# A change to a kernel

A Trainium2 kernel in raw Bass. Each change is traced through the code before it is run; then its result is given, and at the end why.

## The inputs

The reference program's inputs, by name, type and shape:

~~~text
x: float32 [12500, 256]
src: int32 [200000]
dst: int32 [200000]
L0_gnn_W: float32 [256, 512]
L0_gnn_b: float32 [256]
L0_ffn_router_w: float32 [8, 256]
L0_ffn_w1: float32 [8, 256, 256]
L0_ffn_b1: float32 [8, 256]
L0_ffn_w2: float32 [8, 256, 256]
L0_ffn_b2: float32 [8, 256]
~~~

## The kernel

This version passes the check below. Parts that the changes do not touch are left out, as marked.

~~~python
import concourse.bass as bass
from concourse import mybir
from concourse.alu_op_type import AluOpType as ALU
from contextlib import ExitStack
P = 128
N = 12500
D = 256
E = 8
EDGES = 200000
T = (N + P - 1) // P
TAIL = N - (T - 1) * P
NP = T * P
CH = 125
NCH = EDGES // CH
GC = 32
NG = NCH // GC
BITS = 7
EXP0 = 16
POW0 = 4 * 6
GA = 4
H1, H2 = 4, 25
TP = H1 * H2
assert TP >= T
KEY = 16384
B = 7
NB = T // B
XT = 512
XB = XT // P
RB = 14
R = 1 << RB
assert R >= NP + XT
NT = (2 * NP + E * (XT - 1)) // XT
assert NT % 2 == 0
DUMMY = NT - 2 * NP // XT
ROWS = E * R + DUMMY * XT
SCALE = 64.0
EPS = 1e-5
class Count:
    def __init__(self, eng, sem):
        self.eng, self.sem, self.base, self.n = eng, sem, 0, 0
    def start(self, base):
        self.base, self.n = base, 0
    def done(self, instruction):
        instruction.then_inc(self.sem, 1)
        self.n += 1
    def settle(self):
        self.eng.wait_ge(self.sem, self.base + self.n)
def gnn_moe(nc, x, src_cols, edge_rows, wg, bg, rw, w1, b1, w2, b2, out):
    f32, f16, bf16, i32, u16, u8 = (mybir.dt.float32, mybir.dt.float16, mybir.dt.bfloat16, mybir.dt.int32, mybir.dt.uint16,
                               mybir.dt.uint8)
    ACT = mybir.ActivationFunctionType
    AX = mybir.AxisListType
    ds = bass.ds
    SIZE = {f32: 4, i32: 4, f16: 2, bf16: 2, u16: 2}
    agg_rows = nc.dram_tensor("agg_rows", [NP + P, D], f32).ap()
    tok_rows = nc.dram_tensor("tok_rows", [ROWS, 2 * D], f16).ap()
    y_rows = nc.dram_tensor("y_rows", [NT * XT, D], f32).ap()
    ctx = ExitStack()
    with ctx:
        def sb(name, shape, dt):
            return ctx.enter_context(nc.sbuf_tensor(name, shape, dt))
        def sem(name):
            return ctx.enter_context(nc.semaphore(name))
        xs = sb("xs", [P, T, D], f32)
        w1s = sb("w1s", [P, 2, E, 2, D], f16)
        w2s = sb("w2s", [P, 2, E, 2, D], f16)
        wgs = sb("wgs", [P, 2, 2, 2 * D], f16)
        rws = sb("rws", [P, 2, E], f32)
        b1s = sb("b1s", [P, E, 2], f32)
        bgs = sb("bgs", [P, D], f32)
# ... lines 71 to 77 left out
        base8 = sb("base8", [P, E], f32)
        one8 = sb("one8", [P, 1], f32)
        zcol = sb("zcol", [P, 1], f32)
# ... lines 81 to 83 left out
        gat = sb("gat", [P, T], i32)
        slots = sb("slots", [P, 2, T], i32)
        comb = sb("comb", [P, 2, T], f32)
        cnt = sb("cnt", [P, E], f32)
        tab = sb("tab", [P, 2, NT], i32)
        x32 = sb("x32", [P, 2, D], f32)
        pow2 = sb("pow2", [P, NG], i32)
        kcode = sb("kcode", [P, CH], f32)[:, :]
        tri = sb("tri", [P, P], bf16)[:, :]
        ones = sb("ones", [P, P], bf16)[:, :]
        rank = sb("rank", [P, E], f32)[:, :]
        eoff = sb("eoff", [P, E], f32)[:, :]
        zero8 = sb("zero8", [P, E], f32)[:, :]
        msk = sb("msk", [P, B + 1, E], bf16)[:, :, :]
        zt = sb("zt", [P, 1, 2 * D], f16)
        zrow = sb("zrow", [P, E], i32)
        nt8 = sb("nt8", [P, E], i32)[:, :]
        ntf = sb("ntf", [P, E], f32)[:, :]
        cend = sb("cend", [P, E], f32)[:, :]
        jidx = sb("jidx", [P, NT], f32)[:, :]
        tej = sb("tej", [P, NT], f32)[:, :]
        tst = sb("tst", [P, NT], f32)[:, :]
        start = sb("start", [P, E], f32)[:, :]
        yidx = sb("yidx", [P, 2, 2, B], i32)
        arena_bytes = 60000
        arena = sb("arena", [P, arena_bytes], u8)
        class Arena:
            def __init__(self):
                self.at = 0
            def take(self, shape, dt):
                n = SIZE[dt]
                for s in shape[1:]:
                    n *= s
                a = arena[0:shape[0], self.at:self.at + n].bitcast(dt)
                self.at += (n + 31) // 32 * 32
                assert self.at <= arena_bytes, self.at
                names = "abcd"[:len(shape) - 1]
                if len(names) > 1:
                    a = a.rearrange(f"p ({' '.join(names)}) -> p {' '.join(names)}",
                                    **{k: s for k, s in zip(names, shape[1:])})
                return a
        one = Arena()
# ... lines 126 to 129 left out
        prep.at = one.at
# ... lines 131 to 139 left out
        iota = one.take([P, P, 2], bf16)
# ... lines 141 to 144 left out
        sf = one.take([P, 2, D], f32)
        wst = one.take([P, 2, D], f32)
        onesh = one.take([P, P], f16)
        brow = one.take([P, D], f16)
        bpart = xn[0:1, :, :].rearrange("p a d -> p (a d)").bitcast(f16)[:, 0:3 * D].rearrange("p (n d) -> p n d", d=D)
        brest = pb[0:1, 0, :]
        two = Arena()
        er = two.take([P, 2, B, 2 * CH], i32)
        two.at = max(two.at, 33000)
# ... lines 154 to 174 left out
        four = Arena()
# ... lines 176 to 179 left out
        hl = four.take([P, 2, 2, XT], f16)
        yb = four.take([P, 2, XB, D], f32)
        four.at = (max(three.at, four.at) + 31) // 32 * 32
        tge = four.take([P, NT, E], f32)
        which = four.take([P, 2 * T], i32)
        whichf = four.take([P, 2 * T], f32)
        chosen = four.take([P, 2 * T, E], f32)
        b2s = four.take([P, E, D], f32)
        five = Arena()
        yg = five.take([P, 2, 2, B, D], f32)
        bank = [ctx.enter_context(nc.psum_tensor(f"bank{i}", [P, 512], f32)) for i in range(8)]
        s_src, s_small, s_wg = sem("s_src"), sem("s_small"), sem("s_wg")
        s_x = [sem(f"s_x{i}") for i in range(NB // 2)]
# ... lines 193 to 196 left out
        passed, turn = sem("passed"), sem("turn")
# ... lines 198 to 209 left out
        consts3_ready = sem("consts3_ready")
# ... lines 211 to 219 left out
        zrow_ready, zeros_stored, dummies_stored = sem("zrow_ready"), sem("zeros_stored"), sem("dummies_stored")
        tab_ready, zt_ready = sem("tab_ready"), sem("zt_ready")
        xd_full = [sem("xd_full0"), sem("xd_full1")]
        xt4_ready, xt4_hi, xt4_lo, h_ready, gelu_ready, hh_ready, hl_ready, y_ready, y_taken = (
            sem(n) for n in ("xt4_ready", "xt4_hi", "xt4_lo", "h_ready", "gelu_ready", "hh_ready", "hl_ready",
                             "y_ready", "y_taken"))
        y_stored = [sem("y_stored0"), sem("y_stored1")]
        experts_done, yidx_ready = sem("experts_done"), sem("yidx_ready")
        yg_full = [sem("yg_full0"), sem("yg_full1")]
        out_ready, s_out = sem("out_ready"), sem("s_out")
        block = ctx.enter_context(nc.Block())
        x_chunk = T // len(s_x)
        def tokens(a, t, n):
            return a[ds(t * P, n * P), :].rearrange("(s p) d -> p s d", p=P)
        @block.sync
        def _(sp):
            sp.dma_start(srcs, src_cols).then_inc(s_src, 16)
            sp.dma_start(bgs[:, :], bg.rearrange("(a d) -> a d", a=1).broadcast_to([P, D])).then_inc(s_small, 16)
            sp.dma_start(rws[:, :, :].rearrange("p a e -> p (a e)"), rw).then_inc(s_small, 16)
            sp.dma_start(b1s[:, :, :].rearrange("p a e -> p (a e)"), b1).then_inc(s_small, 16)
            sp.dma_start(wgf, wg).then_inc(s_wg, 16)
            for c in range(len(s_x)):
                n = x_chunk if c < len(s_x) - 1 else x_chunk - 1
                sp.dma_start(xs[:, c * x_chunk:c * x_chunk + n, :], tokens(x, c * x_chunk, n)).then_inc(s_x[c], 16)
            sp.wait_ge(zeroed, 1)
            sp.dma_start(xs[0:TAIL, T - 1, :], x[(T - 1) * P:N, :]).then_inc(s_x[-1], 16)
            sp.wait_ge(s_small, 48)
            sp.dma_start(agg_rows[NP:NP + P, :], bgs[:, :]).then_inc(s_brow, 16)
            sp.wait_ge(zt_ready, 1)
            for j in range(DUMMY):
                sp.dma_start(tok_rows[E * R + j * XT:E * R + (j + 1) * XT, :].rearrange("(h p) d -> p h d", p=P),
                             zt[:, :, :].broadcast_to([P, XB, 2 * D])).then_inc(dummies_stored, 16)
            sp.wait_ge(brow_zeroed, 1)
            sp.wait_ge(bparts_ready, 1)
            for n in range(3):
# ... lines 255 to 258 left out
            def store_agg(i):
                for k in range(2):
                    sp.wait_ge(agg_copied, 2 * i + k + 1)
                    sp.dma_start(agg_rows[ds((2 * i + k) * P, P), :], pb[:, k, :]).then_inc(agg_stored[k], 16)
            def store_and_load(i, c, w, e):
                store_agg(i)
                sp.wait_ge(w_prep, i + 1)
                load_weight(w, e, c)
# ... lines 267 to 275 left out
                    store_and_load(2 * E + 2 * e + c, c, w2, e + 1)
            with sp.Fori(4 * E - 2, T // 2) as i:
                store_agg(i)
            sp.wait_ge(zrow_ready, 1)
            sp.dma_start(b2s.rearrange("p a e -> p (a e)"),
                         b2.rearrange("e d -> (e d)").rearrange("(a n) -> a n", a=1).broadcast_to([P, E * D])
                         ).then_inc(s_b2, 16)
            for e in range(E):
                row = sp.value_load(zrow[0:1, e:e + 1], min_val=0, max_val=E * R - XT)
                sp.dma_start(tok_rows[ds(row, XT), :].rearrange("(h p) d -> p h d", p=P),
                             zt[:, :, :].broadcast_to([P, XB, 2 * D])).then_inc(zeros_stored, 16)
            sp.wait_ge(zeros_stored, 16 * E)
            sp.wait_ge(dummies_stored, 16 * DUMMY)
            for k in range(2):
                sp.wait_ge(scattered[k], 16 * 2 * B * (NB // 2))
            sp.wait_ge(tab_ready, 1)
            def load_tile(j, k):
                row = sp.value_load(tab[0:1, 1, ds(j, 1)], min_val=0, max_val=ROWS - XT)
                sp.dma_start(xd[:, k, :, :],
                             tok_rows[ds(row, XT), :].rearrange("(h p) d -> p h d", p=P)).then_inc(xd_full[k], 16)
            def store_tile(j, k):
                sp.wait_ge(y_taken, j + 1)
                sp.dma_start(y_rows[ds(j * XT, XT), :].rearrange("(h p) d -> p h d", p=P),
                             yb[:, k, :, :]).then_inc(y_stored[k], 16)
            for j in range(2):
                load_tile(j, j)
            for j in range(2):
                sp.wait_ge(xt4_ready, j + 1)
                load_tile(j + 2, j)
            with sp.Fori(0, NT // 2 - 2) as i:
                for k in range(2):
                    sp.wait_ge(xt4_ready, 2 * i + k + 3)
                    load_tile(2 * i + k + 4, k)
                    store_tile(2 * i + k, k)
            for j in range(NT - 4, NT):
                store_tile(j, j % 2)
            for k in range(2):
                sp.wait_ge(y_stored[k], 16 * (NT // 2))
            sp.sem_inc(experts_done, 1)
            with sp.Fori(0, NB - 1) as b:
                sp.wait_ge(out_ready, b + 1)
                sp.dma_start(tokens(out, b * B, B), xs[:, ds(b * B, B), :]).then_inc(s_out, 16)
            sp.wait_ge(out_ready, NB)
            sp.dma_start(tokens(out, (NB - 1) * B, B - 1), xs[:, (NB - 1) * B:T - 1, :]).then_inc(s_out, 16)
            sp.dma_start(out[(T - 1) * P:N, :], xs[0:TAIL, T - 1, :]).then_inc(s_out, 16)
            sp.wait_ge(s_out, 16 * (NB + 1))
        @block.gpsimd
        def _(pool):
            did = Count(pool, pool_done)
            gp = nc.gpsimd
            gp.iota(iota, [[1, P], [0, 2]], 0, 0, allow_small_or_imprecise_dtypes=True).then_inc(iota_ready, 1)
            gp.memset(brow, 0.0).then_inc(brow_zeroed, 1)
            for j in range(GC):
                gp.memset(weigh[:, j // 2, :, j % 2], 2.0 ** (BITS * j + EXP0 - 127)).then_inc(iota_ready, 1)
            gp.memset(zt[:, :, :], 0.0).then_inc(zt_ready, 1)
            gp.memset(onesh, 1.0).then_inc(consts_ready, 1)
            did.done(gp.iota(pow2[:, :].bitcast(f32), [[1, NG]], POW0 // 4, 0, allow_small_or_imprecise_dtypes=True))
            gp.memset(xs[:, T - 1, :], 0.0).then_inc(zeroed, 1)
            gp.memset(one8[:, :], 1.0).then_inc(consts_ready, 1)
            gp.memset(zcol[:, :], 0.0).then_inc(consts_ready, 1)
            gp.memset(eps[:, :], EPS).then_inc(iota_ready, 1)
            gp.iota(nid[:, :], [[P, T]], 0, 1, allow_small_or_imprecise_dtypes=True).then_inc(consts_ready, 1)
            did.done(gp.memset(ident[:, :], 0.0))
            did.done(gp.memset(identh[:, :], 0.0))
            did.settle()
            gp.tensor_scalar(pow2[:, :], pow2[:, :].bitcast(f32), float(4 << 23), None, ALU.mult).then_inc(consts_ready, 1)
            for m in (ident, identh):
                gp.affine_select(out=m[:, :], in_=m[:, :], compare_op=ALU.not_equal, fill=1.0, base=0,
                                 pattern=[[-1, P]], channel_multiplier=1).then_inc(consts_ready, 1)
            def prepare_weight(ws, e, m, c, base):
                did.start(base)
                pool.wait_ge(s_wst[c], 16 * m + 16)
                pool.sem_inc(turn, 1)
                did.done(gp.tensor_scalar(wst[:, c, :], wst[:, c, :], SCALE, None, ALU.mult))
# ... lines 350 to 352 left out
                did.settle()
                gp.tensor_tensor(low, wst[:, c, :], high, ALU.subtract).then_inc(w_prep, 1)
            def low_tokens(i, first):
                for k in range(2):
                    pool.wait_ge(x32_ready, 2 * i + k + 1)
                    if not first:
                        pool.wait_ge(g_ready, 2 * i + k - 1)
                    gp.tensor_tensor(xl[:, k, :], x32[:, k, :], xh[:, k, :], ALU.subtract).then_inc(xl_ready, 1)
            def add_self(i):
                for k in range(2):
                    pool.wait_ge(self_copied, 2 * i + k + 1)
                    xt_ = xs[:, ds(2 * i + k, 1), :].rearrange("p a d -> p (a d)")
                    gp.tensor_tensor(xt_, xt_, sf[:, k, :], ALU.add).then_inc(self_added, 1)
            gp.iota(kcode, [[KEY, CH]], KEY, 0, allow_small_or_imprecise_dtypes=True).then_inc(consts3_ready, 1)
            did.done(gp.memset(tri, 1.0))
            gp.memset(ones, 1.0).then_inc(consts3_ready, 1)
            gp.memset(msk, 0.0).then_inc(consts3_ready, 1)
            gp.memset(zero8, 0.0).then_inc(consts3_ready, 1)
            gp.iota(rank, [[-1, E]], E, 0, allow_small_or_imprecise_dtypes=True).then_inc(consts3_ready, 1)
            gp.iota(eoff, [[R, E]], 0, 0, allow_small_or_imprecise_dtypes=True).then_inc(consts3_ready, 1)
            did.settle()
            gp.affine_select(out=tri, in_=tri, compare_op=ALU.is_gt, fill=0.0, base=0,
                             pattern=[[1, P]], channel_multiplier=-1).then_inc(consts3_ready, 1)
            pool.wait_ge(s_small, 48)
            low_tokens(0, True)
            before_w = did.n
# ... lines 379 to 388 left out
            def gather_edges(b, k):
                pool.wait_ge(cid_ready, b + 2)
                pool.sem_inc(turn, 1)
                for s in range(B):
                    gp.indirect_dma_start(er[:, k, s, :], None, edge_rows,
                                          bass.IndirectOffsetOnAxis(cst[:, k, s:s + 1], 0)).then_inc(er_full[k], 16)
            for i in range(T // 2 - 3, T // 2 - 1):
                gather_edges(i - (T // 2 - 3), i - (T // 2 - 3))
# ... lines 397 to 399 left out
            with pool.Fori(1, NB // 2) as i:
                for k in range(2):
                    gather_edges(2 * i + k, k)
            pool.wait_ge(gat_ready, 1)
            for k in range(2):
                pool.wait_ge(agg_stored[k], 16 * (T // 2))
            pool.wait_ge(s_brow, 16)
            def gather_agg(b, k):
                pool.wait_ge(pidx_ready, b + 1)
                pool.sem_inc(turn, 1)
                for s in range(B):
                    gp.indirect_dma_start(pg[:, k, s, :], None, agg_rows,
                                          bass.IndirectOffsetOnAxis(pidx[:, k, s:s + 1], 0)).then_inc(pg_full[k], 16)
            def scatter_tokens(b, k):
                pool.wait_ge(sidx_ready, b + 1)
                pool.sem_inc(turn, 1)
                for s in range(B):
                    for r in range(2):
                        gp.indirect_dma_start(tok_rows, bass.IndirectOffsetOnAxis(sidx[:, k, r, s:s + 1], 0),
                                              thl[:, k, s, :], None).then_inc(scattered[k], 16)
            gather_agg(0, 0)
            gather_agg(1, 1)
# ... lines 422 to 424 left out
                    scatter_tokens(2 * i + k, k)
            for k in range(2):
                scatter_tokens(NB - 2 + k, k)
            pool.wait_ge(experts_done, 1)
            def gather_results(b, k):
                pool.wait_ge(yidx_ready, b + 1)
                pool.sem_inc(turn, 1)
                for s in range(B):
                    for r in range(2):
                        gp.indirect_dma_start(yg[:, k, r, s, :], None, y_rows,
                                              bass.IndirectOffsetOnAxis(yidx[:, k, r, s:s + 1], 0)
                                              ).then_inc(yg_full[k], 16)
            with pool.Fori(0, NB // 2) as i:
                for k in range(2):
                    gather_results(2 * i + k, k)
        @block.scalar
        def _(act):
            sc = nc.scalar
# ... lines 443 to 446 left out
            SA = GA - 1
# ... lines 448 to 461 left out
            def take_transposed(i, first):
                for k in range(2):
                    act.wait_ge(xt_ready, 2 * i + k + 1)
                    sc.activation(xh[:, k, :], bank[k][:, 0:D], ACT.Copy).then_inc(xh_ready, 1)
                    if not first:
                        act.wait_ge(xl_ready, 2 * i + k - 1)
                    sc.activation(x32[:, k, :], bank[k][:, 0:D], ACT.Copy).then_inc(x32_ready, 1)
            def take_products(i, k, first):
                act.wait_ge(g_ready, 2 * i + k + 1)
# ... lines 471 to 475 left out
                sc.activation(sf[:, k, :], bank[2 + k][:, 0:D], ACT.Copy, scale=1.0 / SCALE).then_inc(self_copied, 1)
            def pair_step(i, first, ahead, group):
                take_products(i, 0, first)
                if ahead:
# ... lines 480 to 519 left out
            def take_tokens(j, k, first):
                act.wait_ge(xt4_ready, j + 1)
                if not first:
                    act.wait_ge(h_ready, j - 1)
                sc.activation(xT[:, k, 0, :, :].rearrange("p a b -> p (a b)"),
                              bank[0][:, :].bitcast(f16)[:, 0:2 * XT], ACT.Copy).then_inc(xt4_hi, 1)
# ... lines 526 to 534 left out
            def step_of_two(i, first):
                for k in range(2):
                    take_tokens(2 * i + k + 2, k, False)
                    hidden(2 * i + k + 1, 1 - k, first and k == 0)
# ... lines 539 to 647 left out
            def expert_of(j):
                return pe.value_load(tab[0:1, 0, ds(j, 1)], min_val=0, max_val=E - 1)
# ... lines 650 to 677 left out
            def step_of_two(i, first):
                e = [expert_of(2 * i), expert_of(2 * i + 1), expert_of(2 * i + 2)]
                for k in range(2):
                    j = 2 * i + k
                    tile_in(i + 1, k, j + 2, False)
                    tile_hidden(j + 1, 1 - k, e[k + 1], first and k == 0)
                    tile_out(j, k, e[k], first and k == 0)
# ... lines 685 to 695 left out
        def _(dve):
            ve = nc.vector
            did = Count(dve, vec_done)
            def step(instruction):
                did.done(instruction)
                did.settle()
# ... lines 702 to 735 left out
            def pairs(table, g):
                return table[:, ds(g * GC, GC)].rearrange("p (c q) -> p c q", q=2).unsqueeze(2)
# ... lines 738 to 839 left out
            def give_rows(b, k):
                did.done(ve.tensor_copy(pidx[:, k, :], gat[:, ds(b * B, B)]))
                did.settle()
                dve.sem_inc(pidx_ready, 1)
# ... lines 844 to 869 left out
            def token_batch(b, k, i, first, more, ahead):
                def bc(a):
                    return a.unsqueeze(2).broadcast_to([P, B, E])
                split_tokens(b, k, i, first)
                if more:
                    new_features(b + 1, 1 - k, i + k, ahead)
                dve.wait_ge(lg_ready, b + 1)
                m, q, d, c1, c2 = (r7[:, n, :] for n in range(5))
                logit = bank[2][:, 0:B * E].rearrange("p (a e) -> p a e", e=E)
                step(ve.tensor_reduce(m, logit, AX.X, ALU.max))
                did.done(ve.tensor_tensor(lg, logit, bc(m), ALU.subtract))
                did.settle()
                dve.sem_inc(ldiff_ready, 1)
                if more:
                    normaliser(b + 1)
                dve.wait_ge(lexp_ready, b + 1)
                step(ve.tensor_reduce(q, lex, AX.X, ALU.add))
                step(ve.reciprocal(q, q))
                step(ve.tensor_tensor(pr, lex, bc(q), ALU.mult))
                rk = rank.unsqueeze(1).broadcast_to([P, B, E])
                def pick(top, hot):
                    step(ve.tensor_reduce(top, pr, AX.X, ALU.max))
                    step(ve.tensor_tensor(tmp, pr, bc(top), ALU.is_equal))
                    step(ve.tensor_tensor(tmp, tmp, rk, ALU.mult))
                    step(ve.tensor_reduce(q, tmp, AX.X, ALU.max))
                    step(ve.tensor_tensor(hot, rk, bc(q), ALU.is_equal))
                pick(c1, oh1)
                step(ve.scalar_tensor_tensor(pr, oh1, -2.0, pr, ALU.mult, ALU.add))
                pick(c2, oh2)
                step(ve.tensor_tensor(d, c1, c2, ALU.add))
                step(ve.tensor_scalar(d, d, 1e-12, None, ALU.max))
                step(ve.reciprocal(d, d))
                did.done(ve.tensor_tensor(comb[:, 0, ds(b * B, B)], c1, d, ALU.mult))
                did.done(ve.tensor_tensor(comb[:, 1, ds(b * B, B)], c2, d, ALU.mult))
                did.done(ve.tensor_tensor(msk[:, 0:B, :], oh1, oh2, ALU.add))
                did.settle()
                dve.sem_inc(msk_ready, 1)
                dve.wait_ge(pos_ready, b + 1)
                place = bank[3][:, 0:B * E].rearrange("p (a e) -> p a e", e=E)
                step(ve.tensor_tensor(pos, place, base8[:, :].unsqueeze(1).broadcast_to([P, B, E]), ALU.add))
                for r, hot in ((0, oh1), (1, oh2)):
                    step(ve.tensor_tensor(tmp, hot, pos, ALU.mult))
                    step(ve.tensor_reduce(c1 if r == 0 else c2, tmp, AX.X, ALU.add))
                for r, v in ((0, c1), (1, c2)):
                    did.done(ve.tensor_copy(sidx[:, k, r, :], v))
                    did.done(ve.tensor_copy(slots[:, r, ds(b * B, B)], v))
                did.done(ve.tensor_tensor(base8[:, :], base8[:, :], bank[3][:, B * E:(B + 1) * E], ALU.add))
                did.settle()
                dve.sem_inc(sidx_ready, 1)
            step(ve.tensor_copy(base8[:, :], eoff))
            give_rows(0, 0)
            give_rows(1, 1)
            new_features(0, 0, 0, True)
# ... lines 923 to 931 left out
                    did.start(start3 + (2 * i + k) * PER3)
                    token_batch(2 * i + k, k, i, False, True, True)
            did.start(start3 + (NB - 4) * PER3)
            token_batch(NB - 4, 0, NB // 2 - 2, False, True, True)
            token_batch(NB - 3, 1, NB // 2 - 2, False, True, False)
            token_batch(NB - 2, 0, NB // 2 - 1, False, True, False)
            token_batch(NB - 1, 1, NB // 2 - 1, False, False, False)
            step(ve.tensor_copy(zrow[:, :], base8[:, :]))
            dve.sem_inc(zrow_ready, 1)
            step(ve.tensor_tensor(cnt[:, :], base8[:, :], eoff, ALU.subtract))
            step(ve.tensor_scalar(nt8, cnt[:, :], float(XT - 1), None, ALU.add))
            step(ve.tensor_scalar(nt8, nt8, XT.bit_length() - 1, None, ALU.logical_shift_right))
            step(ve.tensor_copy(ntf, nt8))
            step(ve.tensor_tensor_scan(cend, ntf, zero8, 0.0, ALU.add, ALU.add))
            step(ve.tensor_copy(cnt[:, :], cend))
            step(ve.tensor_copy(base8[:, :], ntf))
            step(ve.tensor_tensor_scan(jidx, one8[:, :].broadcast_to([P, NT]), zcol[:, :].broadcast_to([P, NT]), -1.0, ALU.add,
                                       ALU.add))
            step(ve.tensor_tensor(tge, cnt[:, :].unsqueeze(1).broadcast_to([P, NT, E]),
                                  jidx.unsqueeze(2).broadcast_to([P, NT, E]), ALU.is_le))
            step(ve.tensor_reduce(tej, tge, AX.X, ALU.add))
            step(ve.tensor_tensor(tge, tge, base8[:, :].unsqueeze(1).broadcast_to([P, NT, E]), ALU.mult))
            step(ve.tensor_reduce(tst, tge, AX.X, ALU.add))
            step(ve.tensor_tensor(tst, jidx, tst, ALU.subtract))
            step(ve.tensor_scalar(tst, tst, float(XT), None, ALU.mult))
            step(ve.scalar_tensor_tensor(tab[:, 1, :], tej, float(R), tst, ALU.mult, ALU.add))
            step(ve.tensor_scalar(tab[:, 0, :], tej, float(E - 1), None, ALU.min))
            dve.sem_inc(tab_ready, 1)
            step(ve.tensor_tensor(start, cnt[:, :], base8[:, :], ALU.subtract))
            step(ve.tensor_scalar(start, start, float(XT), None, ALU.mult))
            row = slots[:, :, :].rearrange("p r t -> p (r t)")
            step(ve.tensor_scalar(which, row, RB, None, ALU.logical_shift_right))
            step(ve.tensor_scalar(whichf, which, -1.0, float(E), ALU.mult, ALU.add))
            step(ve.tensor_scalar(row, row, R - 1, None, ALU.bitwise_and))
            step(ve.tensor_tensor(chosen, whichf.unsqueeze(2).broadcast_to([P, 2 * T, E]),
                                  rank.unsqueeze(1).broadcast_to([P, 2 * T, E]), ALU.is_equal))
            step(ve.tensor_tensor(chosen, chosen, start.unsqueeze(1).broadcast_to([P, 2 * T, E]), ALU.mult))
            step(ve.tensor_reduce(whichf, chosen, AX.X, ALU.add))
            step(ve.tensor_tensor(row, row, whichf, ALU.add))
            end4 = did.base + did.n
            def take_tokens(j, k, first):
                dve.wait_ge(xt4_ready, j + 1)
                if not first:
                    dve.wait_ge(h_ready, j - 1)
                ve.tensor_copy(xT[:, k, 1, :, :].rearrange("p a b -> p (a b)"),
                               bank[1][:, :].bitcast(f16)[:, 0:2 * XT]).then_inc(xt4_lo, 1)
            def split_hidden(j, k, first):
                dve.wait_ge(gelu_ready, j + 1)
                if not first:
                    dve.wait_ge(y_ready, j - 1)
                ve.tensor_copy(hh[:, k, :, :], h32[:, k, :, :]).then_inc(hh_ready, 1)
                dve.wait_ge(hh_ready, j + 1)
                ve.tensor_tensor(hl[:, k, :, :], h32[:, k, :, :], hh[:, k, :, :], ALU.subtract).then_inc(hl_ready, 1)
            def take_results(i, j, k, first):
                e = dve.value_load(tab[0:1, 0, ds(j, 1)], min_val=0, max_val=E - 1)
                dve.wait_ge(y_ready, j + 1)
                if not first:
                    dve.wait_ge(y_stored[k], 16 * i)
                bias = b2s[:, ds(e, 1), :].broadcast_to([P, 2, D])
                for h in range(XB // 2):
                    last = ve.scalar_tensor_tensor(yb[:, k, 2 * h:2 * h + 2, :],
                                                   bank[6 + h][:, :].rearrange("p (h d) -> p h d", h=2),
                                                   1.0 / SCALE, bias, ALU.mult, ALU.add)
                last.then_inc(y_taken, 1)
            def step_of_two(i, first):
                for k in range(2):
                    j = 2 * i + k
                    take_tokens(j + 2, k, False)
                    split_hidden(j + 1, 1 - k, first and k == 0)
                    take_results(i, j, k, first)
            take_tokens(0, 0, True)
            take_tokens(1, 1, True)
            split_hidden(0, 0, True)
            dve.wait_ge(s_b2, 16)
            step_of_two(0, True)
            with dve.Fori(1, NT // 2 - 1) as i:
                step_of_two(i, False)
            split_hidden(NT - 1, 1, False)
            take_results(NT // 2 - 1, NT - 2, 0, False)
            take_results(NT // 2 - 1, NT - 1, 1, False)
            def give_slots(b, k, base):
                did.start(base)
                did.done(ve.tensor_copy(yidx[:, k, :, :], slots[:, :, ds(b * B, B)]))
                did.settle()
                dve.sem_inc(yidx_ready, 1)
            def result_batch(b, k, i, ahead, base):
                did.start(base)
                dve.wait_ge(yg_full[k], 16 * 2 * B * i + 16 * 2 * B)
                for r in range(2):
                    for s in range(B):
                        t = b * B + s
                        xt_ = xs[:, ds(t, 1), :].rearrange("p a d -> p (a d)")
                        did.done(ve.scalar_tensor_tensor(xt_, yg[:, k, r, s, :], comb[:, r, ds(t, 1)], xt_, ALU.mult,
                                                         ALU.add))
                    did.settle()
                dve.sem_inc(out_ready, 1)
                if ahead:
                    give_slots(b + 2, k, base + 2 * B)
            give_slots(0, 0, end4)
            give_slots(1, 1, end4 + 1)
            start5 = end4 + 2
            with dve.Fori(0, NB // 2 - 1) as i:
                for k in range(2):
                    result_batch(2 * i + k, k, i, True, start5 + (2 * i + k) * (2 * B + 1))
            for k in range(2):
                result_batch(NB - 2 + k, k, NB // 2 - 1, False, start5 + (NB - 2) * (2 * B + 1) + k * 2 * B)
def kernel(x, src, dst, L0_gnn_W, L0_gnn_b, L0_ffn_router_w, L0_ffn_w1, L0_ffn_b1, L0_ffn_w2, L0_ffn_b2):
    import numpy as np
    import concourse.bacc as bacc
# ... lines 1041 to 1058 left out
    args = [nc.dram_tensor(k, v.shape, mb.dt.from_np(v.dtype), kind="ExternalInput").ap() for k, v in arrays.items()]
    out = nc.dram_tensor("out", (N, D), mb.dt.float32, kind="ExternalOutput").ap()
# ... lines 1061 to 1063 left out
~~~

## The check

Each version is built for the chip and then run in the instruction-level simulator with its race detector on. The run must end, and the outputs must be finite and agree with the reference within bounds. A version can fail by a data race, a semaphore race, a deadlock, NaN or inf, wrong values, a read of memory that it has not written, or a refusal by the build. The simulator fills memory that was never written with NaN and refuses most reads of bytes that still belong to an earlier tile.

## Change 1, to the kernel above

~~~diff
--- before.py
+++ after.py
@@ -26,13 +26,19 @@
 NB = T // B
 XT = 512
 XB = XT // P
-RB = 14
-R = 1 << RB
-assert R >= NP + XT
-NT = (2 * NP + E * (XT - 1)) // XT
-assert NT % 2 == 0
-DUMMY = NT - 2 * NP // XT
-ROWS = E * R + DUMMY * XT
+NBA = NB - 4
+GROUPS = ((0, NBA), (NBA, NB))
+RB = [(((b1 - b0) * B * P + XT) - 1).bit_length() for b0, b1 in GROUPS]
+R = [1 << rb for rb in RB]
+def tiles_for(batches):
+    return (2 * batches * B * P + E * (XT - 1)) // XT // 2 * 2 + 2 * ((2 * batches * B * P + E * (XT - 1)) // XT % 2)
+NTG = [tiles_for(b1 - b0) for b0, b1 in GROUPS]
+NTA, NT = NTG[0], sum(NTG)
+NTM = max(NTG)
+DUMMY = [nt - 2 * (b1 - b0) * B * P // XT for nt, (b0, b1) in zip(NTG, GROUPS)]
+FIRST = [0, (E + 1) * R[0]]
+ROWS = FIRST[1] + (E + 1) * R[1]
+assert all(d * XT <= r for d, r in zip(DUMMY, R)) and FIRST[1] % R[1] == 0
 SCALE = 64.0
 EPS = 1e-5
 class Count:
@@ -54,7 +60,7 @@
     SIZE = {f32: 4, i32: 4, f16: 2, bf16: 2, u16: 2}
     agg_rows = nc.dram_tensor("agg_rows", [NP + P, D], f32).ap()
     tok_rows = nc.dram_tensor("tok_rows", [ROWS, 2 * D], f16).ap()
-    y_rows = nc.dram_tensor("y_rows", [NT * XT, D], f32).ap()
+    y_rows = [nc.dram_tensor(f"y_rows{g}", [NTG[g] * XT, D], f32).ap() for g in range(2)]
     ctx = ExitStack()
     with ctx:
         def sb(name, shape, dt):
@@ -64,7 +70,6 @@
         xs = sb("xs", [P, T, D], f32)
         w1s = sb("w1s", [P, 2, E, 2, D], f16)
         w2s = sb("w2s", [P, 2, E, 2, D], f16)
-        wgs = sb("wgs", [P, 2, 2, 2 * D], f16)
         rws = sb("rws", [P, 2, E], f32)
         b1s = sb("b1s", [P, E, 2], f32)
         bgs = sb("bgs", [P, D], f32)
@@ -84,28 +89,29 @@
         gat = sb("gat", [P, T], i32)
         slots = sb("slots", [P, 2, T], i32)
         comb = sb("comb", [P, 2, T], f32)
+        ends = sb("ends", [P, 2, E], f32)
         cnt = sb("cnt", [P, E], f32)
         tab = sb("tab", [P, 2, NT], i32)
-        x32 = sb("x32", [P, 2, D], f32)
         pow2 = sb("pow2", [P, NG], i32)
         kcode = sb("kcode", [P, CH], f32)[:, :]
         tri = sb("tri", [P, P], bf16)[:, :]
         ones = sb("ones", [P, P], bf16)[:, :]
         rank = sb("rank", [P, E], f32)[:, :]
-        eoff = sb("eoff", [P, E], f32)[:, :]
+        expert_no = sb("expert_no", [P, E], f32)[:, :]
         zero8 = sb("zero8", [P, E], f32)[:, :]
         msk = sb("msk", [P, B + 1, E], bf16)[:, :, :]
         zt = sb("zt", [P, 1, 2 * D], f16)
-        zrow = sb("zrow", [P, E], i32)
+        zrow = sb("zrow", [P, 2, E], i32)
+        offs = sb("offs", [P, 2, E], f32)
         nt8 = sb("nt8", [P, E], i32)[:, :]
         ntf = sb("ntf", [P, E], f32)[:, :]
         cend = sb("cend", [P, E], f32)[:, :]
-        jidx = sb("jidx", [P, NT], f32)[:, :]
-        tej = sb("tej", [P, NT], f32)[:, :]
-        tst = sb("tst", [P, NT], f32)[:, :]
+        jidx = sb("jidx", [P, NTM], f32)[:, :]
+        tej = sb("tej", [P, NTM], f32)[:, :]
+        tst = sb("tst", [P, NTM], f32)[:, :]
         start = sb("start", [P, E], f32)[:, :]
-        yidx = sb("yidx", [P, 2, 2, B], i32)
-        arena_bytes = 60000
+        yidx = sb("yidx", [P, 2, B], i32)
+        arena_bytes = 66560
         arena = sb("arena", [P, arena_bytes], u8)
         class Arena:
             def __init__(self):
@@ -145,6 +151,8 @@
         sf = one.take([P, 2, D], f32)
         wst = one.take([P, 2, D], f32)
         onesh = one.take([P, P], f16)
+        wgs = one.take([P, 2, 2, 2 * D], f16)
+        x32 = one.take([P, 2, D], f32)
         brow = one.take([P, D], f16)
         bpart = xn[0:1, :, :].rearrange("p a d -> p (a d)").bitcast(f16)[:, 0:3 * D].rearrange("p (n d) -> p n d", d=D)
         brest = pb[0:1, 0, :]
@@ -180,13 +188,14 @@
         hl = four.take([P, 2, 2, XT], f16)
         yb = four.take([P, 2, XB, D], f32)
         four.at = (max(three.at, four.at) + 31) // 32 * 32
-        tge = four.take([P, NT, E], f32)
+        b2s = four.take([P, E, D], f32)
+        five = Arena()
+        five.at = four.at
+        yg = five.take([P, 2, B, D], f32)
+        tge = four.take([P, NTM, E], f32)
         which = four.take([P, 2 * T], i32)
         whichf = four.take([P, 2 * T], f32)
         chosen = four.take([P, 2 * T, E], f32)
-        b2s = four.take([P, E, D], f32)
-        five = Arena()
-        yg = five.take([P, 2, 2, B, D], f32)
         bank = [ctx.enter_context(nc.psum_tensor(f"bank{i}", [P, 512], f32)) for i in range(8)]
         s_src, s_small, s_wg = sem("s_src"), sem("s_small"), sem("s_wg")
         s_x = [sem(f"s_x{i}") for i in range(NB // 2)]
@@ -246,9 +255,11 @@
             sp.wait_ge(s_small, 48)
             sp.dma_start(agg_rows[NP:NP + P, :], bgs[:, :]).then_inc(s_brow, 16)
             sp.wait_ge(zt_ready, 1)
-            for j in range(DUMMY):
-                sp.dma_start(tok_rows[E * R + j * XT:E * R + (j + 1) * XT, :].rearrange("(h p) d -> p h d", p=P),
-                             zt[:, :, :].broadcast_to([P, XB, 2 * D])).then_inc(dummies_stored, 16)
+            for g in range(2):
+                for j in range(DUMMY[g]):
+                    row = FIRST[g] + E * R[g] + j * XT
+                    sp.dma_start(tok_rows[row:row + XT, :].rearrange("(h p) d -> p h d", p=P),
+                                 zt[:, :, :].broadcast_to([P, XB, 2 * D])).then_inc(dummies_stored, 16)
             sp.wait_ge(brow_zeroed, 1)
             sp.wait_ge(bparts_ready, 1)
             for n in range(3):
@@ -276,16 +287,17 @@
                     store_and_load(2 * E + 2 * e + c, c, w2, e + 1)
             with sp.Fori(4 * E - 2, T // 2) as i:
                 store_agg(i)
-            sp.wait_ge(zrow_ready, 1)
+            for g in range(2):
+                sp.wait_ge(zrow_ready, g + 1)
+                for e in range(E):
+                    row = sp.value_load(zrow[0:1, g, e:e + 1], min_val=0, max_val=ROWS - XT)
+                    sp.dma_start(tok_rows[ds(row, XT), :].rearrange("(h p) d -> p h d", p=P),
+                                 zt[:, :, :].broadcast_to([P, XB, 2 * D])).then_inc(zeros_stored, 16)
             sp.dma_start(b2s.rearrange("p a e -> p (a e)"),
                          b2.rearrange("e d -> (e d)").rearrange("(a n) -> a n", a=1).broadcast_to([P, E * D])
                          ).then_inc(s_b2, 16)
-            for e in range(E):
-                row = sp.value_load(zrow[0:1, e:e + 1], min_val=0, max_val=E * R - XT)
-                sp.dma_start(tok_rows[ds(row, XT), :].rearrange("(h p) d -> p h d", p=P),
-                             zt[:, :, :].broadcast_to([P, XB, 2 * D])).then_inc(zeros_stored, 16)
-            sp.wait_ge(zeros_stored, 16 * E)
-            sp.wait_ge(dummies_stored, 16 * DUMMY)
+            sp.wait_ge(zeros_stored, 16 * 2 * E)
+            sp.wait_ge(dummies_stored, 16 * sum(DUMMY))
             for k in range(2):
                 sp.wait_ge(scattered[k], 16 * 2 * B * (NB // 2))
             sp.wait_ge(tab_ready, 1)
@@ -293,28 +305,43 @@
                 row = sp.value_load(tab[0:1, 1, ds(j, 1)], min_val=0, max_val=ROWS - XT)
                 sp.dma_start(xd[:, k, :, :],
                              tok_rows[ds(row, XT), :].rearrange("(h p) d -> p h d", p=P)).then_inc(xd_full[k], 16)
-            def store_tile(j, k):
+            def store_tile(j, k, g):
                 sp.wait_ge(y_taken, j + 1)
-                sp.dma_start(y_rows[ds(j * XT, XT), :].rearrange("(h p) d -> p h d", p=P),
+                sp.dma_start(y_rows[g][ds((j - g * NTA) * XT, XT), :].rearrange("(h p) d -> p h d", p=P),
                              yb[:, k, :, :]).then_inc(y_stored[k], 16)
+            def pair(i, g):
+                for k in range(2):
+                    sp.wait_ge(xt4_ready, 2 * i + k + 3)
+                    load_tile(2 * i + k + 4, k)
+                    store_tile(2 * i + k, k, g)
+            def store_out(b):
+                sp.wait_ge(out_ready, b + 1)
+                sp.dma_start(tokens(out, b * B, B), xs[:, ds(b * B, B), :]).then_inc(s_out, 16)
             for j in range(2):
                 load_tile(j, j)
             for j in range(2):
                 sp.wait_ge(xt4_ready, j + 1)
                 load_tile(j + 2, j)
-            with sp.Fori(0, NT // 2 - 2) as i:
-                for k in range(2):
-                    sp.wait_ge(xt4_ready, 2 * i + k + 3)
-                    load_tile(2 * i + k + 4, k)
-                    store_tile(2 * i + k, k)
-            for j in range(NT - 4, NT):
-                store_tile(j, j % 2)
+            with sp.Fori(0, NTA // 2) as i:
+                pair(i, 0)
+            for k in range(2):
+                sp.wait_ge(y_stored[k], 16 * (NTA // 2))
+            sp.sem_inc(experts_done, 1)
+            pair(NTA // 2, 1)
+            pair(NTA // 2 + 1, 1)
+            with sp.Fori(NTA // 2 + 2, NT // 2 - 2) as i:
+                pair(i, 1)
+                store_out(i - (NTA // 2 + 2))
+            for i in range(NT // 2 - 2, NT // 2):
+                for k in range(2):
+                    store_tile(2 * i + k, k, 1)
+                store_out(i - (NTA // 2 + 2))
             for k in range(2):
                 sp.wait_ge(y_stored[k], 16 * (NT // 2))
             sp.sem_inc(experts_done, 1)
-            with sp.Fori(0, NB - 1) as b:
-                sp.wait_ge(out_ready, b + 1)
-                sp.dma_start(tokens(out, b * B, B), xs[:, ds(b * B, B), :]).then_inc(s_out, 16)
+            store_out(NBA - 1)
+            with sp.Fori(NBA, NB - 1) as b:
+                store_out(b)
             sp.wait_ge(out_ready, NB)
             sp.dma_start(tokens(out, (NB - 1) * B, B - 1), xs[:, (NB - 1) * B:T - 1, :]).then_inc(s_out, 16)
             sp.dma_start(out[(T - 1) * P:N, :], xs[0:TAIL, T - 1, :]).then_inc(s_out, 16)
@@ -369,7 +396,7 @@
             gp.memset(msk, 0.0).then_inc(consts3_ready, 1)
             gp.memset(zero8, 0.0).then_inc(consts3_ready, 1)
             gp.iota(rank, [[-1, E]], E, 0, allow_small_or_imprecise_dtypes=True).then_inc(consts3_ready, 1)
-            gp.iota(eoff, [[R, E]], 0, 0, allow_small_or_imprecise_dtypes=True).then_inc(consts3_ready, 1)
+            gp.iota(expert_no, [[1, E]], 0, 0, allow_small_or_imprecise_dtypes=True).then_inc(consts3_ready, 1)
             did.settle()
             gp.affine_select(out=tri, in_=tri, compare_op=ALU.is_gt, fill=0.0, base=0,
                              pattern=[[1, P]], channel_multiplier=-1).then_inc(consts3_ready, 1)
@@ -425,18 +452,18 @@
                     scatter_tokens(2 * i + k, k)
             for k in range(2):
                 scatter_tokens(NB - 2 + k, k)
-            pool.wait_ge(experts_done, 1)
-            def gather_results(b, k):
-                pool.wait_ge(yidx_ready, b + 1)
-                pool.sem_inc(turn, 1)
-                for s in range(B):
-                    for r in range(2):
-                        gp.indirect_dma_start(yg[:, k, r, s, :], None, y_rows,
-                                              bass.IndirectOffsetOnAxis(yidx[:, k, r, s:s + 1], 0)
-                                              ).then_inc(yg_full[k], 16)
-            with pool.Fori(0, NB // 2) as i:
-                for k in range(2):
-                    gather_results(2 * i + k, k)
+            def gather_results(b, g):
+                for r in range(2):
+                    pool.wait_ge(yidx_ready, 2 * b + r + 1)
+                    pool.sem_inc(turn, 1)
+                    for s in range(B):
+                        gp.indirect_dma_start(yg[:, r, s, :], None, y_rows[g],
+                                              bass.IndirectOffsetOnAxis(yidx[:, r, s:s + 1], 0)
+                                              ).then_inc(yg_full[r], 16)
+            for g, (b0, b1) in enumerate(GROUPS):
+                pool.wait_ge(experts_done, g + 1)
+                with pool.Fori(b0, b1) as b:
+                    gather_results(b, g)
         @block.scalar
         def _(act):
             sc = nc.scalar
@@ -916,7 +943,10 @@
                 did.done(ve.tensor_tensor(base8[:, :], base8[:, :], bank[3][:, B * E:(B + 1) * E], ALU.add))
                 did.settle()
                 dve.sem_inc(sidx_ready, 1)
-            step(ve.tensor_copy(base8[:, :], eoff))
+            did.done(ve.tensor_scalar(base8[:, :], expert_no, float(R[0]), None, ALU.mult))
+            did.done(ve.tensor_scalar(offs[:, 0, :], expert_no, float(R[0]), None, ALU.mult))
+            did.done(ve.tensor_scalar(offs[:, 1, :], expert_no, float(R[1]), float(FIRST[1]), ALU.mult, ALU.add))
+            did.settle()
             give_rows(0, 0)
             give_rows(1, 1)
             new_features(0, 0, 0, True)
@@ -932,42 +962,52 @@
                     did.start(start3 + (2 * i + k) * PER3)
                     token_batch(2 * i + k, k, i, False, True, True)
             did.start(start3 + (NB - 4) * PER3)
+            def group_ends(g):
+                did.done(ve.tensor_copy(ends[:, g, :], base8[:, :]))
+                did.done(ve.tensor_copy(zrow[:, g, :], base8[:, :]))
+                did.settle()
+                dve.sem_inc(zrow_ready, 1)
+                if g == 0:
+                    step(ve.tensor_copy(base8[:, :], offs[:, 1, :]))
+            group_ends(0)
             token_batch(NB - 4, 0, NB // 2 - 2, False, True, True)
             token_batch(NB - 3, 1, NB // 2 - 2, False, True, False)
             token_batch(NB - 2, 0, NB // 2 - 1, False, True, False)
             token_batch(NB - 1, 1, NB // 2 - 1, False, False, False)
-            step(ve.tensor_copy(zrow[:, :], base8[:, :]))
-            dve.sem_inc(zrow_ready, 1)
-            step(ve.tensor_tensor(cnt[:, :], base8[:, :], eoff, ALU.subtract))
-            step(ve.tensor_scalar(nt8, cnt[:, :], float(XT - 1), None, ALU.add))
-            step(ve.tensor_scalar(nt8, nt8, XT.bit_length() - 1, None, ALU.logical_shift_right))
-            step(ve.tensor_copy(ntf, nt8))
-            step(ve.tensor_tensor_scan(cend, ntf, zero8, 0.0, ALU.add, ALU.add))
-            step(ve.tensor_copy(cnt[:, :], cend))
-            step(ve.tensor_copy(base8[:, :], ntf))
-            step(ve.tensor_tensor_scan(jidx, one8[:, :].broadcast_to([P, NT]), zcol[:, :].broadcast_to([P, NT]), -1.0, ALU.add,
-                                       ALU.add))
-            step(ve.tensor_tensor(tge, cnt[:, :].unsqueeze(1).broadcast_to([P, NT, E]),
-                                  jidx.unsqueeze(2).broadcast_to([P, NT, E]), ALU.is_le))
-            step(ve.tensor_reduce(tej, tge, AX.X, ALU.add))
-            step(ve.tensor_tensor(tge, tge, base8[:, :].unsqueeze(1).broadcast_to([P, NT, E]), ALU.mult))
-            step(ve.tensor_reduce(tst, tge, AX.X, ALU.add))
-            step(ve.tensor_tensor(tst, jidx, tst, ALU.subtract))
-            step(ve.tensor_scalar(tst, tst, float(XT), None, ALU.mult))
-            step(ve.scalar_tensor_tensor(tab[:, 1, :], tej, float(R), tst, ALU.mult, ALU.add))
-            step(ve.tensor_scalar(tab[:, 0, :], tej, float(E - 1), None, ALU.min))
+            group_ends(1)
+            step(ve.tensor_tensor_scan(jidx, one8[:, :].broadcast_to([P, NTM]), zcol[:, :].broadcast_to([P, NTM]), -1.0,
+                                       ALU.add, ALU.add))
+            for g, (b0, b1) in enumerate(GROUPS):
+                n, j0 = NTG[g], g * NTA
+                step(ve.tensor_tensor(cnt[:, :], ends[:, g, :], offs[:, g, :], ALU.subtract))
+                step(ve.tensor_scalar(nt8, cnt[:, :], float(XT - 1), None, ALU.add))
+                step(ve.tensor_scalar(nt8, nt8, XT.bit_length() - 1, None, ALU.logical_shift_right))
+                step(ve.tensor_copy(ntf, nt8))
+                step(ve.tensor_tensor_scan(cend, ntf, zero8, 0.0, ALU.add, ALU.add))
+                ge, te, ts = tge[:, 0:n, :], tej[:, 0:n], tst[:, 0:n]
+                step(ve.tensor_tensor(ge, cend.unsqueeze(1).broadcast_to([P, n, E]),
+                                      jidx[:, 0:n].unsqueeze(2).broadcast_to([P, n, E]), ALU.is_le))
+                step(ve.tensor_reduce(te, ge, AX.X, ALU.add))
+                step(ve.tensor_tensor(ge, ge, ntf.unsqueeze(1).broadcast_to([P, n, E]), ALU.mult))
+                step(ve.tensor_reduce(ts, ge, AX.X, ALU.add))
+                step(ve.tensor_tensor(ts, jidx[:, 0:n], ts, ALU.subtract))
+                step(ve.tensor_scalar(ts, ts, float(XT), float(FIRST[g]), ALU.mult, ALU.add))
+                step(ve.scalar_tensor_tensor(tab[:, 1, j0:j0 + n], te, float(R[g]), ts, ALU.mult, ALU.add))
+                step(ve.tensor_scalar(tab[:, 0, j0:j0 + n], te, float(E - 1), None, ALU.min))
+                step(ve.tensor_tensor(start, cend, ntf, ALU.subtract))
+                step(ve.tensor_scalar(start, start, float(XT), None, ALU.mult))
+                for r in range(2):
+                    m = (b1 - b0) * B
+                    row, wh, wf, ch = slots[:, r, b0 * B:b1 * B], which[:, 0:m], whichf[:, 0:m], chosen[:, 0:m, :]
+                    step(ve.tensor_scalar(wh, row, RB[g], None, ALU.logical_shift_right))
+                    step(ve.tensor_scalar(wf, wh, -1.0, float(E + FIRST[g] // R[g]), ALU.mult, ALU.add))
+                    step(ve.tensor_scalar(row, row, R[g] - 1, None, ALU.bitwise_and))
+                    step(ve.tensor_tensor(ch, wf.unsqueeze(2).broadcast_to([P, m, E]),
+                                          rank.unsqueeze(1).broadcast_to([P, m, E]), ALU.is_equal))
+                    step(ve.tensor_tensor(ch, ch, start.unsqueeze(1).broadcast_to([P, m, E]), ALU.mult))
+                    step(ve.tensor_reduce(wf, ch, AX.X, ALU.add))
+                    step(ve.tensor_tensor(row, row, wf, ALU.add))
             dve.sem_inc(tab_ready, 1)
-            step(ve.tensor_tensor(start, cnt[:, :], base8[:, :], ALU.subtract))
-            step(ve.tensor_scalar(start, start, float(XT), None, ALU.mult))
-            row = slots[:, :, :].rearrange("p r t -> p (r t)")
-            step(ve.tensor_scalar(which, row, RB, None, ALU.logical_shift_right))
-            step(ve.tensor_scalar(whichf, which, -1.0, float(E), ALU.mult, ALU.add))
-            step(ve.tensor_scalar(row, row, R - 1, None, ALU.bitwise_and))
-            step(ve.tensor_tensor(chosen, whichf.unsqueeze(2).broadcast_to([P, 2 * T, E]),
-                                  rank.unsqueeze(1).broadcast_to([P, 2 * T, E]), ALU.is_equal))
-            step(ve.tensor_tensor(chosen, chosen, start.unsqueeze(1).broadcast_to([P, 2 * T, E]), ALU.mult))
-            step(ve.tensor_reduce(whichf, chosen, AX.X, ALU.add))
-            step(ve.tensor_tensor(row, row, whichf, ALU.add))
             end4 = did.base + did.n
             def take_tokens(j, k, first):
                 dve.wait_ge(xt4_ready, j + 1)
@@ -999,42 +1039,46 @@
                     take_tokens(j + 2, k, False)
                     split_hidden(j + 1, 1 - k, first and k == 0)
                     take_results(i, j, k, first)
+            def give_slots(b, r, base):
+                did.start(base)
+                did.done(ve.tensor_copy(yidx[:, r, :], slots[:, r, ds(b * B, B)]))
+                did.settle()
+                dve.sem_inc(yidx_ready, 1)
+            PER5 = 2 * (B + 1)
+            def result_batch(b, ahead):
+                for r in range(2):
+                    base = end4 + 2 + PER5 * b + (B + 1) * r
+                    did.start(base)
+                    dve.wait_ge(yg_full[r], 16 * B * b + 16 * B)
+                    for s in range(B):
+                        t = b * B + s
+                        xt_ = xs[:, ds(t, 1), :].rearrange("p a d -> p (a d)")
+                        did.done(ve.scalar_tensor_tensor(xt_, yg[:, r, s, :], comb[:, r, ds(t, 1)], xt_, ALU.mult,
+                                                         ALU.add))
+                    did.settle()
+                    if ahead:
+                        give_slots(b + 1, r, base + B)
+                    else:
+                        did.n += 1
+                dve.sem_inc(out_ready, 1)
             take_tokens(0, 0, True)
             take_tokens(1, 1, True)
             split_hidden(0, 0, True)
             dve.wait_ge(s_b2, 16)
+            give_slots(0, 0, end4)
+            give_slots(0, 1, end4 + 1)
             step_of_two(0, True)
-            with dve.Fori(1, NT // 2 - 1) as i:
+            with dve.Fori(1, NTA // 2 + 1) as i:
                 step_of_two(i, False)
+            with dve.Fori(NTA // 2 + 1, NT // 2 - 1) as i:
+                step_of_two(i, False)
+                result_batch(i - (NTA // 2 + 1), True)
             split_hidden(NT - 1, 1, False)
             take_results(NT // 2 - 1, NT - 2, 0, False)
             take_results(NT // 2 - 1, NT - 1, 1, False)
-            def give_slots(b, k, base):
-                did.start(base)
-                did.done(ve.tensor_copy(yidx[:, k, :, :], slots[:, :, ds(b * B, B)]))
-                did.settle()
-                dve.sem_inc(yidx_ready, 1)
-            def result_batch(b, k, i, ahead, base):
-                did.start(base)
-                dve.wait_ge(yg_full[k], 16 * 2 * B * i + 16 * 2 * B)
-                for r in range(2):
-                    for s in range(B):
-                        t = b * B + s
-                        xt_ = xs[:, ds(t, 1), :].rearrange("p a d -> p (a d)")
-                        did.done(ve.scalar_tensor_tensor(xt_, yg[:, k, r, s, :], comb[:, r, ds(t, 1)], xt_, ALU.mult,
-                                                         ALU.add))
-                    did.settle()
-                dve.sem_inc(out_ready, 1)
-                if ahead:
-                    give_slots(b + 2, k, base + 2 * B)
-            give_slots(0, 0, end4)
-            give_slots(1, 1, end4 + 1)
-            start5 = end4 + 2
-            with dve.Fori(0, NB // 2 - 1) as i:
-                for k in range(2):
-                    result_batch(2 * i + k, k, i, True, start5 + (2 * i + k) * (2 * B + 1))
-            for k in range(2):
-                result_batch(NB - 2 + k, k, NB // 2 - 1, False, start5 + (NB - 2) * (2 * B + 1) + k * 2 * B)
+            with dve.Fori(NT // 2 - 1 - (NTA // 2 + 1), NB - 1) as b:
+                result_batch(b, True)
+            result_batch(NB - 1, False)
 def kernel(x, src, dst, L0_gnn_W, L0_gnn_b, L0_ffn_router_w, L0_ffn_w1, L0_ffn_b1, L0_ffn_w2, L0_ffn_b2):
     import numpy as np
     import concourse.bacc as bacc
~~~

### Trace

1. The hunks in order.
- Constants: two groups of batches (0..9, 10..13), with lists `RB`, `R`, `NTG`, `DUMMY`, `FIRST`.
- `y_rows` becomes two DRAM tensors.
- `wgs` and `x32` move from own tensors into arena `one`. `ends`, `offs`, `expert_no` are new, `zrow` gains a group axis, `yidx` shrinks, and `arena_bytes` is 66560.
- In `four`, `b2s` moves forward and `yg` follows it, sharing bytes with `tge`, `which`, `whichf`, `chosen`.
- sync: dummy and zero rows per group, `experts_done` raised twice, output stores mixed into the tile loop.
- gpsimd: `expert_no`, and gathers per batch and rank `r`.
- vector: `group_ends`, tables per group, `result_batch` inside the expert loop.

2. Constants. T=98, NB=14, NBA=10. Group 0: 8960+512=9472 gives RB=14, R=16384. Group 1: 3584+512=4096 gives RB=12, R=4096. `tiles_for(10)`: 22008//512=42, even. `tiles_for(4)`: 11256//512=21, raised to 22. NTA=42, NT=64, DUMMY=[7,8], FIRST=[0,147456], ROWS=184320. The assert holds: 3584<=16384, 4096<=4096, and 147456=36*4096.

3. Can an expert's rows spill? Worst case in group 1 is 3584 tokens plus a 512-row zero block, exactly 4096. The largest `zrow` is 147456+28672+3584=179712, under the bound 183808. The largest dummy tile starts at 147456+32768+7*512=183808, equal to ROWS-XT. Used tiles are at least 35 and 14, so dummies never exceed 7 and 8. It fits with no slack.

4. Slot decoding. A group 1 slot is 147456+4096e+p; shifting by 12 gives 36+e, and `E + FIRST[g] // R[g]`=44 gives 8-e, which equals `rank[e]`. The mask leaves p. `start` is `(cend-ntf)*XT`, relative to the group, and the store uses `(j - g * NTA) * XT`. The two agree. All values stay far below 2^24, so the fp32 arithmetic of the Vector engine is exact, as the Trainium skill's VectorE page states.

5. When does `base8` change group? The loop's batches end at 9, because `did.start(start3 + (NB - 4) * PER3)` follows. `group_ends(0)` copies `ends` and `zrow`, settles, raises `zrow_ready` and then loads `offs[:, 1, :]` with `step`. `token_batch(10)` adds `base8` only afterwards. The three extra increments come after that `did.start` and continue its count, so each settle target remains a true count. `offs` is written and settled before `give_rows(0, 0)`, and `expert_no` keeps the iota's place and its `consts3_ready` increment.

6. Do early zero stores race the scatters? Group 0's zeros start at the final `base8` of batch 9; every group 0 scatter is below it, and group 1 begins at 147456. The bytes are disjoint. `load_tile` follows full waits on `zeros_stored` 16*16, `dummies_stored` 16*15 and both `scattered` totals.

7. sync loop. `pair(i, 0)`, i=0..20, loads tiles 4..45 and stores 0..41, so `y_stored[k]` reaches 16*21, the wait before the first `experts_done`. Pairs 21 and 22 follow, then i=23..29 with `store_out(0..6)`, then stores 60..63 with `store_out(7)` and `store_out(8)`. Each `y_stored` reaches 16*32. Then come `store_out(9)`, 10..12, and two last DMAs: 15 in all, equal to `16 * (NB + 1)`.

8. vector loop. Steps 1..21 run plain; i=22..30 adds `result_batch(0..8)`; afterwards 9..12, then 13. Each batch is done once.

9. Can sync and vector wait on each other? sync at i=23 waits `out_ready` 1, raised at vector i=22. Vector step 22 needs tiles 46 and 47, loaded by `pair(21)`, and `y_stored` 16*22, met by `pair(21)`. `result_batch(0)` needs gathers that need `experts_done` 1, raised before `pair(21)`. For a middle trip, sync i=26 waits `out_ready` 4, from vector i=25, whose tiles 52 and 53 came from `pair(24)`. At the end, sync stores 62 and 63 after vector's closing `take_results`, which wait for nothing later; `store_out(8)` needs vector i=30, already past. Batch 10 needs `experts_done` 2, raised before `store_out(9)`. No cycle appears.

10. Gather handshakes. `yidx_ready` is raised in the order (0,0),(0,1),(1,0),(1,1), matching the wait `2 * b + r + 1`. `yg_full[r]` is awaited at 112*(b+1), and the next gathers of that `r` cannot be issued before `give_slots(b + 1, r, ...)`, which follows `did.settle()`. Full counts therefore cannot be filled by a later batch, the hazard the skill's DMA page describes for shared semaphores. `yidx[:, r, :]` is rewritten only after the gathers that read it finish. The bases advance 7+1 per `r`, matching `PER5`=16.

11. Does `yg` clash with live expert buffers? It starts after `b2s`, beyond `max(three.at, four.at)`. It shares bytes with `tge` and `chosen`, last used before `tab_ready` behind `step` settles; `yidx_ready` comes later on the same engine. Writing `y_rows[1]` while gathering `y_rows[0]` touches separate tensors.

12. Arena capacity. The old tail after `four.at` was 1792+800+800+6272+8192=17856, so the base was at most 42144. The new end is at most 42144+8192+14336=64672, under 66560; the other tail, 9216, is smaller. Arena `one` grows by 4096+2048=6144, at most 66144. Outside the arena 6144 bytes are freed and the arena takes 6560 more, with a few small tensors: growth of a few hundred bytes.

13. Are moved `wgs` and `x32` overwritten while live? `x32` is written by `take_transposed` and read by `low_tokens`, both in the first phase. `two` starts its later buffers at 33000, and the final pairs overlap the first `gather_edges`. The offsets within `one` and `two`, and the last reads of `wgs`, are in left-out lines (arena lines, node_linear, edge_batch). The printed lines neither show a clash nor exclude one.

14. `b2s` is now loaded after `zrow_ready` 2, above `three.at`, so the token batches' buffers are not under it. `take_results` reads it only after `s_b2`. The operands `zrow[0:1, g, e:e + 1]` and `cend.unsqueeze(1)` have the forms used elsewhere, and PSUM use is unchanged.

15. Weighing: counts, row ranges and handshakes all close, and no fault is met on any printed line. The riskiest new access is the gather into `yg` during the experts, closed by `experts_done` and by `yidx_ready` after the settle. The remaining doubt is the arena overlap of step 13, which would show as a data race. The forecast is a pass.

Verdict before the run: it passes the check (chance of passing: 70 in 100).

### Result

The version deadlocked.

~~~text
DeadlockException: Deadlock detected!
simulate(): machine quiescent with 5 timeline(s) still parked — deadlock:
  The program has branches, so an instruction said to be still to come may never run.
  Core 0: DVE is stuck at I-6473 (EventSemaphore, just after kernel.py:1056): vec_done (Sem117) is 1530 and must be >= 1531. Everything found on this core that adds to it has run; DVE I-6471 (TensorScalarPtr, kernel.py:1056) is the last in program order.
  Core 0: PL is stuck at I-6488 (EventSemaphore): barrier_Pool_Activation_PE_DVE_SP_gather (Sem96) is 2 and must be >= 4. DVE I-6483 (Drain, just after kernel.py:1056) would add 1, but comes 2 instructions after I-6473, where DVE is stuck; 1 more instruction would add to it.
  Core 0: PE is stuck at I-6482 (EventSemaphore, just after kernel.py:700): barrier_Pool_Activation_PE_DVE_SP_release (Sem97) is 0 and must be >= 1. PL I-6489 (EventSemaphore) would add 4, but comes 1 instruction after I-6488, where PL is stuck.
  Core 0: SP is stuck at I-854 (DMACopy, kernel.py:346): out_ready (Sem187) is 13 and must be >= 14. DVE I-6473 (EventSemaphore, just after kernel.py:1056) would add 1, but DVE is stuck at it.
  Core 0: ACT is stuck at I-6480 (EventSemaphore, just after kernel.py:559): barrier_Pool_Activation_PE_DVE_SP_release (Sem97) is 0 and must be >= 1. PL I-6489 (EventSemaphore) would add 4, but comes 1 instruction after I-6488, where PL is stuck.
~~~

## Trying a fix

The message has DVE waiting for `vec_done` 1531 at 1530, after its last `TensorScalarPtr` has run: one increment short. The wait is the settle for `r` = 1 in `result_batch(NB - 1, False)`. Its target is `end4 + 2 + 16 * 13 + 8 + 7`, but with `ahead` false no `give_slots` follows `r` = 0, so only 7, not 8, increments lie between the two bases. `did.n += 1` cannot supply the eighth: it raises no semaphore, and the next `did.start(base)` resets it. The change's `base` line with `(B + 1) * r` for every batch set this off. SP's `out_ready` 14 and the barrier waits follow from it. A repair can count B per `r` when no slots are given. Changing the base leaves the earlier batches' targets as they are, and the useless `else` goes.

~~~diff
--- before.py
+++ after.py
@@ -1048,5 +1048,5 @@
             def result_batch(b, ahead):
                 for r in range(2):
-                    base = end4 + 2 + PER5 * b + (B + 1) * r
+                    base = end4 + 2 + PER5 * b + (B + 1 if ahead else B) * r
                     did.start(base)
                     dve.wait_ge(yg_full[r], 16 * B * b + 16 * B)
@@ -1059,6 +1059,4 @@
                     if ahead:
                         give_slots(b + 1, r, base + B)
-                    else:
-                        did.n += 1
                 dve.sem_inc(out_ready, 1)
             take_tokens(0, 0, True)
~~~

The last settle now waits for 1530, the count reached once all 14 updates of the last batch are done. `out_ready` then reaches 14, and the two closing stores bring `s_out` to its 15 completions. No space total changes, and the batches with `ahead` true keep their bases. The remaining risk is a wrong value or a late race that the deadlock hid, in group decoding or a shared arena byte. The run had passed nearly every access, so a pass is likely. Chance of passing: 90 in 100.

The patched version passed the check.

The run confirms the recount of the last batch's target and that nothing the deadlock hid fails the check; the patched version was not run on a chip. The changed base cures the fault: the settle still waits for both passes of the last batch, and no overlap or part of the change is given up. Removing the `else` was not tested alone, but by the code it is inert. The other printed bases of this phase need no mending.

## Why change 1 failed

`did.settle()` waits for `vec_done` to reach `self.base + self.n`, so a hand-written base must equal the increments made before it. That rule comes from `Count`. Before the change, the last batches had a single settle base each, spaced by `k * 2 * B`, with no slot for an absent `give_slots`.

A chip would hang too: by the code no further increment exists, and the Trainium skill's page on debugging hangs lists unsatisfiable semaphore waits as a cause.

The trace in hindsight. Step 10 went wrong: "The bases advance 7+1 per `r`, matching `PER5`=16." That holds only when `ahead` is true. The last trip, `result_batch(NB - 1, False)`, was named in step 8 merely as done once, and its settle target was never computed. The printed `else: did.n += 1` marked the place; reading `Count` beside it would have led to the recount.

Step 9's "No cycle appears" looked only at waits between engines and missed a wait that its own engine cannot meet. Step 15's claim that counts and handshakes all close is false for the same reason. The arena overlap left open in step 13 did not show: the patched version, which does not alter the arena, passed.

To carry over. When settle targets are computed from hand-written bases, recount the real semaphore increments on the trip that skips an optional instruction. A bump of the Python counter increments no semaphore and is lost at the next `start`.
